# A change to a kernel

A Trainium2 kernel in Tile for eight cores. Each change is traced through the code before it is run; then its result is given, and at the end why.

## The inputs

From the reference program:

~~~python
kernel_name = 'mk_macaron_d2_jaxref_r4_27bbb6'
~~~

The reference program's inputs, by name, type and shape, before any split over the cores:

~~~text
L0_attn_x: bfloat16 [4, 1024, 256]
L0_attn_W: bfloat16 [32, 256]
L0_attn_b: bfloat16 [32]
L0_ffn_w_gate: bfloat16 [704, 256]
L0_ffn_w_up: bfloat16 [704, 256]
L0_ffn_w_down: bfloat16 [256, 704]
L1_attn_w_attn: bfloat16 [768, 256]
L1_attn_b_attn: bfloat16 [768]
L1_attn_w_proj: bfloat16 [256, 256]
L1_attn_b_proj: bfloat16 [256]
L1_ffn_gate_w: bfloat16 [256, 8]
L1_ffn_gate_b: bfloat16 [8]
L1_ffn_sw1: bfloat16 [1, 256, 512]
L1_ffn_sb1: bfloat16 [1, 512]
L1_ffn_sw2: bfloat16 [1, 256, 256]
L1_ffn_sb2: bfloat16 [1, 256]
L1_ffn_rw1: bfloat16 [8, 256, 512]
L1_ffn_rb1: bfloat16 [8, 512]
L1_ffn_rw2: bfloat16 [8, 256, 256]
L1_ffn_rb2: bfloat16 [8, 256]
~~~

## The kernel

This version passes the check below. Parts that the changes do not touch are left out, as marked.

~~~python
from contextlib import ExitStack
import numpy as np
import concourse.bass as bass
from concourse import mybir
from concourse.libnrt import (
    TRN2_NUM_CORES_PER_NODE,
    PhysicalAddress,
    get_dma_mask_from_physical,
    logical_to_physical_core_id,
)
BF = mybir.dt.bfloat16
F16 = mybir.dt.float16
F32 = mybir.dt.float32
I32 = mybir.dt.int32
AF = mybir.ActivationFunctionType
ALU = mybir.AluOpType
AX = mybir.AxisListType
NODE = TRN2_NUM_CORES_PER_NODE
GROUP = [list(range(8))]
BN = 44
WSC = 256.0
XSC = 16.0
HSC = 4.0
def input_shard_spec():
    return {
        "L0_attn_x": (("core_a", "core_b"), None, None),
        "L0_ffn_w_down": (("core_a", "core_b", "hbm"), None),
    }
def _arms():
    same = all(
        logical_to_physical_core_id(i, 0, trn_type="TRN2")
        == logical_to_physical_core_id(i, 1, trn_type="TRN2")
        for i in range(NODE)
    )
    return NODE if same else 4 * NODE
def _route(arm, rank):
    base = arm.logical - arm.logical % 8
    dst = logical_to_physical_core_id(base + rank, arm.node_id_4, trn_type="TRN2")
    pa = PhysicalAddress.from_phys(dst)
    mask = get_dma_mask_from_physical(int(arm) % NODE, dst)
    return pa, mask
def kernel(tc, ins, outs):
    nc = tc.nc
    with ExitStack() as st:
        _Kernel(tc, nc, ins, outs[0], st).run()
class _Kernel:
    def __init__(self, tc, nc, ins, out, st):
        self.rot = 0
        self.tc, self.nc, self.ins, self.out = tc, nc, ins, out
        self.keep = st.enter_context(tc.tile_pool(name="keep", bufs=1))
        self.st = st
        self.dram = st.enter_context(tc.tile_pool(name="dr", bufs=1, space=bass.MemoryType.DRAM))
    def weave(self, tasks):
        done, live = set(), [list(t) for t in tasks]
        while live:
            for t in list(live):
                if not set(t[2]) <= done:
                    continue
# ... lines 59 to 63 left out
                except StopIteration:
                    live.remove(t)
                    done.add(t[0])
    def big(self, name="big"):
        return self.psum.tile([128, 2, 512], F32, name=name, tag="big", bufs=2)
    def cv(self, name="cv"):
        return self.psum.tile([128, 2, 512], F32, name=name, tag="cv", bufs=1)
    def any3(self, name):
        self.rot = (self.rot + 1) % 3
        return self.cv(name) if self.rot == 2 else self.big(name)
    def sm(self, shape=(128, 512), dt=F32, name="sm"):
        return self.psum.tile(list(shape), dt, name=name, tag="sm", bufs=self.nsm)
    def w(self, shape, dt, tag, bufs=2):
        return self.work.tile(list(shape), dt, name=tag, tag=tag, bufs=bufs)
    def k(self, shape, dt, name):
        return self.keep.tile(list(shape), dt, name=name)
    def phase(self, name):
        s = ExitStack()
        self.nsm = 4 if name == "a" else 2
        self.psum = s.enter_context(self.tc.tile_pool(
            name="ps" + name, bufs=2, space=bass.MemoryType.PSUM, reuse_waits="tile"))
        self.kp = s.enter_context(self.tc.tile_pool(name="kp" + name, bufs=1, reuse_waits="tile"))
        self.work = s.enter_context(self.tc.tile_pool(name="wk" + name, bufs=2, reuse_waits="tile"))
        return s
    def kk(self, shape, dt, name):
        return self.kp.tile(list(shape), dt, name=name)
    def load(self):
        nc, ins = self.nc, self.ins
        warm = self.k([1, 8], F32, "warm")
        nc.vector.memset(warm[:], 0.0)
        nc.scalar.activation(warm[:], warm[:], AF.Silu)
        pid = nc.sync.partition_id()
        par = pid % 2
        x = ins["L0_attn_x"]
        self.xin = self.kk([128, 4, 256], BF, "xin")
        wg = ins["L0_ffn_w_gate"][:, :].rearrange("(b j) k -> j b k", j=16)
        wu = ins["L0_ffn_w_up"][:, :].rearrange("(b j) k -> j b k", j=16)
        self.wgu_raw = self.kk([88, 2, 256], BF, "wgu_raw")
        for m, src in enumerate((wg, wu)):
            for i in range(2):
                nc.sync.dma_start(
                    out=self.wgu_raw[i * 44:(i + 1) * 44, m, :],
                    in_=src[bass.ds(pid * 2 + i, 1), :, :].rearrange("o b k -> (o b) k"),
                )
        self.wd_raw = self.kk([128, 176], BF, "wd_raw")
        for a in range(4):
            nc.scalar.dma_start(
                out=self.wd_raw[a * 32:(a + 1) * 32, :],
                in_=ins["L0_ffn_w_down"][:, a * 176:(a + 1) * 176],
            )
        nc.sync.dma_start(
            out=self.xin[:, 0:2, :], in_=x[0, bass.ds(par * 256, 256), :].rearrange("(t p) c -> p t c", p=128)
        )
        nc.sync.dma_start(
            out=self.xin[:, 2:4, :], in_=x[0, bass.ds(768 - par * 256, 256), :].rearrange("(t p) c -> p t c", p=128)
        )
        ident = np.eye(128, dtype=np.float32)
        kk = np.arange(128)[:, None]
        qq = np.arange(128)[None, :]
        mask = ((kk <= qq) & ~((qq % 2 == 1) & (kk == qq - 1))).astype(np.float32)
        flags = np.zeros((2, 128, 4), np.float32)
        for p in range(2):
            flags[p, :, 0] = p
            flags[p, :, 1] = 1 - p
        sel = np.zeros((128, 1024), np.float32)
        for e in range(8):
            sel[e, e * 128:(e + 1) * 128] = 1
        bones = np.zeros((128, 4), np.float32)
        for h in range(4):
            bones[h * 32:h * 32 + 16, h] = 1
        tab = nc.inline_tensor(np.concatenate([ident, mask, bones], 1), name="tab_const")
        ftab = nc.inline_tensor(flags, name="flag_const")
        stab = nc.inline_tensor(sel[:8], name="sel_const")
        tabs = self.kk([128, 260], F32, "tabs")
        nc.scalar.dma_start(out=tabs[:], in_=tab[:, :])
        self.flags = self.k([128, 4], F32, "flags")
        nc.sync.dma_start(
            out=self.flags[:], in_=ftab[bass.ds(par, 1), :, :].rearrange("o p c -> (o p) c")
        )
        self.par, self.npar = self.flags[:, 0:1], self.flags[:, 1:2]
        self.idf = tabs[:, 0:128]
        self.id16 = self.k([128, 128], F16, "id16")
        self.idb = self.k([128, 128], BF, "idb")
        self.mask = self.k([128, 128], BF, "mask")
        self.bones = self.k([128, 4], F16, "bones")
        nc.vector.tensor_copy(self.id16[:], tabs[:, 0:128])
        nc.gpsimd.tensor_copy(self.idb[:], tabs[:, 0:128])
        nc.gpsimd.tensor_copy(self.mask[:], tabs[:, 128:256])
        nc.gpsimd.tensor_copy(self.bones[:], tabs[:, 256:260])
        self.ones = self.k([1, 512], BF, "ones")
        nc.vector.memset(self.ones[:], 1.0)
        self.zrow = self.k([1, 128], BF, "zrow")
        nc.vector.memset(self.zrow[:], 0.0)
        self.nhalf = self.k([128, 8], F32, "nhalf")
        nc.vector.memset(self.nhalf[:], -0.5)
        self.sel = self.k([8, 8, 128], F16, "sel")
        nc.gpsimd.dma_start(out=self.sel[:].rearrange("p a b -> p (a b)"), in_=stab[:, :])
        self.cw_raw = self.kk([32, 256], BF, "cw_raw")
        nc.scalar.dma_start(out=self.cw_raw[:], in_=ins["L0_attn_W"][:, :])
        self.cb = self.k([1, 32], BF, "cb")
        nc.scalar.dma_start(out=self.cb[:], in_=ins["L0_attn_b"][:].unsqueeze(0))
        self.gw = self.k([128, 2, 8], BF, "gw")
# ... lines 166 to 176 left out
        ba = ins["L1_attn_b_attn"]
        nc.sync.dma_start(
            out=self.bpad[:, :, :, 0:16],
            in_=ba[0:512].rearrange("(o g h d) -> o g h d", o=1, g=8, h=4),
        )
        self.bv = self.k([128, 2], BF, "bv")
        nc.sync.dma_start(out=self.bv[:], in_=ba[512:768].rearrange("(c p) -> p c", p=128))
        self.bp = self.k([1, 256], BF, "bp")
        nc.sync.dma_start(out=self.bp[:], in_=ins["L1_attn_b_proj"][:].unsqueeze(0))
        zero = self.kk([128, 324], F16, "zero")
        nc.vector.memset(zero[:], 0.0)
        self.band = []
        for t in range(2):
            b = self.dram.tile([2, 20736], F16, name=f"band{t}")
            nc.scalar.dma_start(out=b[:].rearrange("a (p n) -> (a p) n", n=324), in_=zero[:])
            self.band.append(b)
        self.res = self.k([128, 4, 256], F32, "res")
    def load_late(self):
        nc, ins = self.nc, self.ins
        gate = self.wdn[0:1, 0, 0:1]
        self.w1 = self.k([128, 9, 2, 512], BF, "w1")
# ... lines 198 to 210 left out
        nc.sync.dma_start(out=self.wp_raw[:], in_=ins["L1_attn_w_proj"][:, :].rearrange("(n p) c -> p n c", p=128))
    def ln_stats(self, srcs):
        nc = self.nc
        n = len(srcs)
        mv = self.w([128, n, 2], F32, f"lnmv{n}", 3)
        for i, s in enumerate(srcs):
            st = self.w([128, 6], F32, "lnst", 4)
            nc.vector.bn_stats(st[:], s)
            nc.vector.bn_aggr(mv[:, i], st[:])
        ve = self.w([128, n], F32, f"lnve{n}", 3)
        rs = self.w([128, n], F32, f"lnrs{n}", 3)
        nb = self.w([128, n], F32, f"lnnb{n}", 3)
        nc.gpsimd.tensor_scalar(ve[:], mv[:, :, 1], 1e-5, None, ALU.add)
        nc.gpsimd.tensor_tensor(rs[:], ve[:], self.nhalf[:, 0:n], ALU.pow)
        nc.vector.scalar_tensor_tensor(nb[:], mv[:, :, 0], -1.0, rs[:], ALU.mult, ALU.mult)
        return [(rs[:, i:i + 1], nb[:, i:i + 1]) for i in range(n)]
    def apply(self, dst, src, sb):
        self.nc.scalar.activation(dst, src, AF.Identity, scale=sb[0], bias=sb[1])
    def exp01(self, dst, src, shape):
        nc = self.nc
        t = self.w(shape, F32, f"ex_t{shape[1]}")
        d = self.w(shape, F32, f"ex_d{shape[1]}")
        nc.scalar.activation(t[:], src, AF.Tanh, scale=0.5)
        nc.vector.tensor_scalar(d[:], t[:], -1.0, 1.0, ALU.mult, ALU.add)
        nc.vector.reciprocal(d[:], d[:])
        nc.vector.scalar_tensor_tensor(dst, t[:], 1.0, d[:], ALU.add, ALU.mult)
    def quant(self, src, p, nb, out, tag, floor=1e-12, sc=1.0, nudge=False, veng=None, oeng=None, nt=1):
        nc = self.nc
        veng, oeng = veng or nc.vector, oeng or nc.vector
        def bc(a):
            return a.unsqueeze(1).to_broadcast([p, 16, nb])
# ... lines 242 to 252 left out
        def qt(dt, tg, bufs=2):
            if n <= 256:
                t = self.w([128, 256], dt, tg + "s", bufs)[:, 0:n]
            else:
                t = self.w([128, 704], dt, tg, bufs)[:, 0:n]
            return t.rearrange("p (a b) -> p a b", b=nb)
# ... lines 259 to 271 left out
        def split(a):
            return a if nt == 1 else a.rearrange("p j (t b) -> p j t b", t=nt)
# ... lines 274 to 283 left out
        pt = self.sm((128, 2, 2, 128), F16, "wt")
# ... lines 285 to 298 left out
    def ffn_weights_down(self):
# ... lines 300 to 313 left out
        pt = self.sm((128, 6, 32), F16, "wt")
# ... lines 315 to 321 left out
        with tc.collective(replica_groups=GROUP, shared_outs=[self.wdn[:]], sems=1) as cc:
# ... lines 323 to 326 left out
            cc.wait_inc(cc.sems[0], 16, acquire=[self.wdn[:]])
    def ffn_in(self, src, res):
        nc = self.nc
        (sb,) = self.ln_stats([src])
# ... lines 331 to 335 left out
        pt = self.sm((128, 2, 128), F16, "fxt")
# ... lines 337 to 342 left out
        res.append(xt)
    def ffn_out(self, res, src, dst):
        nc = self.nc
        xt = res[0]
# ... lines 347 to 369 left out
        pt = self.sm((128, 6, 128), F16, "fht")
# ... lines 371 to 385 left out
        nc.vector.scalar_tensor_tensor(dst, po[:], 0.5 / (WSC * HSC), src, ALU.mult, ALU.add)
    def ffn(self, src, dst):
        res = []
        yield from self.ffn_in(src, res)
        yield
        yield from self.ffn_out(res, src, dst)
    def conv_setup(self):
        nc = self.nc
        pt = self.sm((128, 2, 32), BF, "cwt")
        for kc in range(2):
            nc.tensor.transpose(pt[:, kc, :], self.cw_raw[:, kc * 128:(kc + 1) * 128], self.idb[0:32, 0:32])
        self.cwT = self.k([128, 2, 32], BF, "cwT")
        nc.vector.tensor_copy(self.cwT[:], pt[:])
        self.cxn = self.kk([128, 4, 256], F16, "cxn")
        self.halo = self.kk([32, 2, 256], F16, "halo")
    def conv_ln(self, t):
        (sb,) = self.ln_stats([self.res[:, t, :]])
        self.apply(self.cxn[:, t, :], self.res[:, t, :], sb)
        yield
# ... lines 405 to 423 left out
    def conv(self, half):
        nc = self.nc
        xn = self.cxn
        ts = (2 * half, 2 * half + 1)
        pt = self.sm((128, 2, 2, 128), F16, "cxt")
# ... lines 429 to 431 left out
        xT = self.w([128, 2, 2, 128], F16, "cxT")
        nc.scalar.copy(xT[:], pt[:])
        yield
        pl = self.sm((128, 2, 32), F32, "cpl")[:]
# ... lines 436 to 439 left out
        mx = self.w([128, 2], F32, "cmx")
        nc.vector.tensor_reduce(mx[:], pl, op=ALU.max, axis=AX.X)
        lg = self.w([128, 2, 32], F32, "clg")
# ... lines 443 to 446 left out
        sm = self.w([128, 2], F32, "csm")
        nc.vector.tensor_reduce(sm[:], ex[:], op=ALU.add, axis=AX.X)
        rc = self.w([128, 2], F32, "crc")
        nc.vector.reciprocal(rc[:], sm[:])
        wt = self.w([128, 2, 32], F16, "cw")
        nc.vector.tensor_tensor(wt[:], ex[:], rc[:].unsqueeze(2).to_broadcast([128, 2, 32]), ALU.mult)
        b = self.band[half]
        nc.sync.dma_start(out=b[:, 0:128 * 161].rearrange("t (l c) -> l t c", c=161)[:, :, 0:32], in_=wt[:])
        yield
        bd = self.w([128, 2, 160], F16, "cband")
        nc.sync.dma_start(out=bd[:], in_=b[:, 0:128 * 160].rearrange("t (l c) -> l t c", c=160))
        yield
        yield
        pt = self.sm((128, 2, 2, 128), F16, "cbt")
        bT = self.w([128, 2, 2, 128], F16, "cbT")
        for i in range(2):
            nc.tensor.transpose(pt[:, i, 0, :], bd[:, i, 0:128], self.id16[:])
            nc.tensor.transpose(pt[0:32, i, 1, :], bd[:, i, 128:160], self.id16[:])
        nc.scalar.copy(bT[:, :, 0, :], pt[:, :, 0, :])
        nc.vector.tensor_copy(bT[0:32, :, 1, :], pt[0:32, :, 1, :])
        yield
        for i, t in enumerate(ts):
            po = self.sm((128, 256), F32, "cpo")
            nxt = self.halo[:, half, :] if i else xn[0:32, t + 1, :]
            nc.tensor.matmul(po[:], bT[:, i, 0, :], xn[:, t, :], start=True, stop=False)
            nc.tensor.matmul(po[:], bT[0:32, i, 1, :], nxt, start=False, stop=True)
            nc.vector.tensor_tensor(self.res[:, t, :], po[:], self.res[:, t, :], ALU.add)
    def moe_setup(self):
        nc = self.nc
        pt = self.sm((128, 36), BF, "b1t")
        nc.tensor.transpose(pt[:], self.b1_raw[:], self.idb[0:36, 0:36])
        self.b1 = self.k([128, 36], F32, "b1")
        nc.vector.tensor_copy(self.b1[:], pt[:])
    def route(self, ts, xT, cwT):
        nc = self.nc
        n = len(ts)
        sb = self.ln_stats([self.res[:, t, :] for t in ts])
        c1 = self.cv("mt")
        pl = c1[:, 1, 0:n * 8].rearrange("p (t e) -> p t e", t=n)
        for i, t in enumerate(ts):
            xf = self.w([128, 256], F32, "mxf")
            self.apply(xf[:], self.res[:, t, :], sb[i])
            xh = self.w([128, 2, 256], F16, "mxh")
            nc.vector.tensor_copy(xh[:, 0, :], xf[:])
            nc.vector.tensor_tensor(xh[:, 1, :], xf[:], xh[:, 0, :], ALU.subtract)
            pt = self.big("mtt")[:].bitcast(F16)[:, 0, 0:512].rearrange("p (i c t) -> p i c t", i=2, c=2)
            for k in range(2):
                for kc in range(2):
                    nc.tensor.transpose(pt[:, k, kc, :], xh[:, k, kc * 128:(kc + 1) * 128], self.id16[:])
            xl = self.w([128, 2, 128], F16, "mxl")
            nc.scalar.copy(xT[:, :, i * 128:(i + 1) * 128], pt[:, 0])
            nc.vector.tensor_copy(xl[:], pt[:, 1])
            for kc in range(2):
                nc.tensor.matmul(pl[:, i], xT[:, kc, i * 128:(i + 1) * 128], self.gw[:, kc, :], start=kc == 0, stop=False)
                nc.tensor.matmul(pl[:, i], xl[:, kc, :], self.gw[:, kc, :], start=False, stop=False)
            nc.tensor.matmul(pl[:, i], self.ones[:, 0:128], self.gb[:], start=False, stop=True)
        lg = self.w([128, 4, 8], F32, "mlg")[:, 0:n]
        nc.vector.tensor_copy(lg, pl)
        top = self.w([128, 4, 8], F32, "mtop")[:, 0:n]
        for i in range(n):
            nc.vector.max(top[:, i], lg[:, i])
        ls = self.w([128, 4, 8], F32, "mls")[:, 0:n]
        nc.vector.tensor_tensor(ls, lg, top[:, :, 0:1].to_broadcast([128, n, 8]), ALU.subtract)
        ex = self.w([128, 4, 8], F32, "mex")[:, 0:n]
        self.exp01(ex.rearrange("p t e -> p (t e)"), ls.rearrange("p t e -> p (t e)"), [128, n * 8])
        sm = self.w([128, 4], F32, "msm")[:, 0:n]
        nc.vector.tensor_reduce(sm, ex, op=ALU.add, axis=AX.X)
        rc = self.w([128, 4], F32, "mrc")[:, 0:n]
        nc.vector.reciprocal(rc, sm)
        cwm = self.w([128, 4, 8], F32, "mcwm")[:, 0:n]
        nc.vector.tensor_tensor(cwm, lg, top[:, :, 1:2].to_broadcast([128, n, 8]), ALU.is_ge)
        nc.vector.tensor_tensor(ex, ex, rc.unsqueeze(2).to_broadcast([128, n, 8]), ALU.mult)
        cw = self.w([128, 4, 8], F16, "mcw")[:, 0:n]
        nc.vector.tensor_tensor(cw, cwm, ex, ALU.mult)
        pc = c1[:].bitcast(F16)[0:8, 0, 0:n * 128]
        for i in range(n):
            nc.tensor.transpose(pc[:, i * 128:(i + 1) * 128], cw[:, i], self.id16[:])
        nc.vector.tensor_copy(cwT[0:8], pc)
    def moe(self, ts, final, dst):
        nc = self.nc
        n = len(ts)
        N = n * 128
        xT = self.w([128, 2, 512], F16, "mxT", 2)[:, :, 0:N]
        cwT = self.w([9, 512], F16, "mcwT", 2)[:, 0:N]
        nc.gpsimd.memset(cwT, 1.0)
        self.route(ts, xT, cwT)
        na = (n + 1) // 2
        acc = [self.sm((128, 2, 256), F32, "macc") for _ in range(na)]
        for a in acc:
            nc.tensor.matmul(
                a[:].rearrange("p a b -> p (a b)"), self.zrow[:], self.ones[:], start=True, stop=False
            )
        for e in (8, 0, 1, 2, 3, 4, 5, 6, 7):
            h = self.w([128, 2, 512], F16, "mh", 3)
            hs = h if e == 8 else self.w([128, 2, 512], F16, "mhs", 3)
            for j in range(2):
                ps = self.any3("mab")
                for m in range(2):
                    f0 = m * 256 + j * 128
                    for kc in range(2):
                        nc.tensor.matmul(
                            ps[:, m, 0:N], self.w1[:, e, kc, f0:f0 + 128], xT[:, kc, :], start=kc == 0, stop=kc == 1
                        )
                sa = self.w([128, 512], F16, "msa", 4)[:, 0:N]
                nc.scalar.activation(sa, ps[:, 0, 0:N], AF.Silu, bias=self.b1[:, e * 4 + j:e * 4 + j + 1])
                nc.vector.scalar_tensor_tensor(
                    h[:, j, 0:N], ps[:, 1, 0:N], self.b1[:, e * 4 + 2 + j:e * 4 + 3 + j], sa, ALU.add, ALU.mult
                )
                if e < 8:
                    nc.gpsimd.tensor_tensor(hs[:, j, 0:N], h[:, j, 0:N], cbs[:, e, 0:N], ALU.mult)
            if e == 8:
                cbs = self.w([128, 8, 512], F16, "mcbs", 1)
                for g in range(4):
                    pb = self.any3("mcb")
                    for i in range(2):
                        nc.tensor.matmul(
                            pb[:, i, 0:N], self.sel[:, 2 * g + i, :], cwT[0:8, :], start=True, stop=True
                        )
                    nc.scalar.copy(cbs[:, 2 * g:2 * g + 2, 0:N], pb[:, :, 0:N])
            for i in range(n):
                for j in range(2):
                    nc.tensor.matmul(
                        acc[i // 2][:, i % 2, :], hs[:, j, i * 128:(i + 1) * 128], self.w2[:, e, j, :],
                        start=False, stop=False,
                    )
        for i in range(n):
            nc.tensor.matmul(
                acc[i // 2][:, i % 2, :], cwT[:, i * 128:(i + 1) * 128], self.b2[:], start=False, stop=i % 2 == 1,
            )
        for i, t in enumerate(ts):
            nc.vector.scalar_tensor_tensor(
                dst[:, t, :], acc[i // 2][:, i % 2, :], 0.5, self.res[:, t, :], ALU.mult, ALU.add
            )
    def attn_setup(self):
        nc = self.nc
        self.wqk = self.k([128, 2, 8, 128], BF, "wqk")
        nc.gpsimd.memset(self.wqk[:], 0.0)
        self.wv = self.k([128, 2, 256], BF, "wv")
        self.wp = self.k([128, 2, 256], BF, "wp")
        for kc in range(2):
            for i in range(3):
                pt = self.sm((128, 2, 128), BF, "wat")
                for s in range(2):
                    nc.tensor.transpose(pt[:, s, :], self.wa_raw[:, 2 * i + s, kc * 128:(kc + 1) * 128], self.idb[:])
                if i < 2:
                    for s in range(2):
# ... lines 593 to 595 left out
                        )
                else:
                    nc.vector.tensor_copy(self.wv[:, kc, :], pt[:].rearrange("p a b -> p (a b)"))
            pt = self.sm((128, 2, 128), BF, "wat")
            for s in range(2):
                nc.tensor.transpose(pt[:, s, :], self.wp_raw[:, s, kc * 128:(kc + 1) * 128], self.idb[:])
            nc.vector.tensor_copy(self.wp[:, kc, :], pt[:].rearrange("p a b -> p (a b)"))
        self.vaf = self.k([128, 2176], BF, "va")
        nc.gpsimd.memset(self.vaf[:].bitcast(I32), 0x3F803F80)
        self.va = self.vaf[:].rearrange("p (a b c) -> p a b c", a=8, b=16)
        pt = self.sm((128, 8), F32, "wab")
        for g in range(8):
            nc.tensor.matmul(
                pt[:, g:g + 1], self.bpad[:, g].rearrange("p h d -> p (h d)"), self.ones[:, 0:1], start=True, stop=True
            )
        self.bqk = self.k([128, 8], F32, "bqk")
        nc.vector.tensor_copy(self.bqk[:], pt[:])
        bvb = self.k([128, 2, 128], BF, "bvb")
        nc.vector.tensor_copy(bvb[:], self.bv[:].unsqueeze(2).to_broadcast([128, 2, 128]))
        po = self.sm((128, 256), F32, "wpb")
        nc.tensor.matmul(po[:], self.ones[:, 0:128], self.bp[:], start=True, stop=False)
        for kc in range(2):
            nc.tensor.matmul(po[:], bvb[:, kc, :], self.wp[:, kc, :], start=False, stop=kc == 1)
        self.bpb = self.k([128, 256], F32, "bpb")
        nc.vector.tensor_copy(self.bpb[:], po[:])
    def proj_qk(self, dst, g8, xT, n):
        nc = self.nc
        ps = self.any3("qk")
        for kc in range(2):
            nc.tensor.matmul(ps[:, 0, 0:n], self.wqk[:, kc, g8, :], xT[:, kc, :], start=kc == 0, stop=kc == 1)
        nc.vector.tensor_scalar(dst, ps[:, 0, 0:n], self.bqk[:, g8:g8 + 1], None, ALU.add)
    def proj_v(self, slot, xT):
        nc = self.nc
        ps = self.any3("v")
        for kc in range(2):
            nc.tensor.matmul(ps[:, 0, 0:256], xT[:, kc, :], self.wv[:, kc, :], start=kc == 0, stop=kc == 1)
        nc.vector.tensor_copy(self.va[:, slot, :, 0:16], ps[:, 0, 0:256].rearrange("p (h d) -> p h d", d=16))
    def attention(self):
        nc, tc = self.nc, self.tc
        xT = self.kk([128, 2, 512], F16, "axT")
        sb = self.ln_stats([self.res[:, t, :] for t in range(4)])
        for t in range(4):
            xn = self.w([128, 256], F16, "axn")
            self.apply(xn[:], self.res[:, t, :], sb[t])
            pt = self.sm((128, 2, 128), F16, "axt")
            for kc in range(2):
                nc.tensor.transpose(pt[:, kc, :], xn[:, kc * 128:(kc + 1) * 128], self.id16[:])
            nc.scalar.copy(xT[:, :, t * 128:(t + 1) * 128], pt[:])
        peer = self.kk([128, 2, 512], F16, "apeer")
        with tc.collective(replica_groups=GROUP, shared_outs=[peer[:]], sems=1, stream="pair") as cc:
            for arm in tc.SwitchCoreId([mybir.EngineType.Pool], n=_arms()):
                pa, m = _route(arm, (arm.logical % 8) ^ 1)
                cc.remote_dma(
                    peer[:].rearrange("p a b -> p (a b)"), xT[:].rearrange("p a b -> p (a b)"),
                    remote_sem=cc.sems[0], pid=pa.pnc, routing_id=pa.rid, dma_engine_mask=m,
                )
                cc.wait_inc(cc.sems[0], bin(m).count("1"), acquire=[peer[:]])
        q = self.kk([128, 4, 512], F16, "aq")
        kx = self.kk([128, 4, 1024], F16, "ak")
        for g in range(4):
            self.proj_qk(q[:, g, :], g, xT[:], 512)
            self.proj_qk(kx[:, g, 0:512], 4 + g, xT[:], 512)
        for t in range(4):
            self.proj_v(t, xT[:, :, t * 128:(t + 1) * 128])
        pk = self.kk([128, 2, 512], F16, "apk")
        tmp = self.w([128, 2, 256], F16, "atmp", 1)
        nc.vector.tensor_copy(pk[:, :, 0:256], peer[:, :, 0:256])
        nc.vector.tensor_scalar(tmp[:], peer[:, :, 0:256], self.par, None, ALU.mult)
        nc.vector.scalar_tensor_tensor(pk[:, :, 256:512], peer[:, :, 256:512], self.npar, tmp[:], ALU.mult, ALU.add)
        for g in range(4):
            self.proj_qk(kx[:, g, 512:1024], 4 + g, pk[:], 512)
        for t in range(4):
            self.proj_v(4 + t, pk[:, :, t * 128:(t + 1) * 128])
        qx = self.kk([128, 4, 256], F16, "aqx")
        tm2 = self.w([128, 4, 256], F16, "atm2", 1)
        nc.vector.tensor_scalar(tm2[:], q[:, :, 0:256], self.par, None, ALU.mult)
        nc.vector.scalar_tensor_tensor(qx[:], q[:, :, 256:512], self.npar, tm2[:], ALU.mult, ALU.add)
        y = self.kk([128, 4, 4, 4, 16], F16, "ay")
        for t in range(4):
            nc.gpsimd.tensor_tensor(self.res[:, t, :], self.res[:, t, :], self.bpb[:], ALU.add)
        slots = (
            (q, 0, 0, 0, True),
            (q, 256, 256, 2, True),
            (q, 256, 0, 2, False),
            (q, 256, 512, 2, False),
            (qx, 0, 768, 4, False),
        )
        yps = {}
        def open_group(g):
            yp = self.sm((128, 6, 4, 17), F32, "yp")
            nc.tensor.matmul(
                yp[:].rearrange("p t h d -> p (t h d)"), self.zrow[:], self.ones[:, 0:408], start=True, stop=False
            )
            yps[g] = yp
        def score(g, which):
            yp = yps[g]
            for si in which:
                qt, q0, k0, yt, diag = slots[si]
                for hp in range(2):
                    ps = self.any3("s")
                    for i in range(2):
                        r = (hp * 2 + i) * 32
                        nc.tensor.matmul(
                            ps[:, i, 0:256], kx[r:r + 32, g, k0:k0 + 128], qt[r:r + 32, g, q0:q0 + 256],
                            start=True, stop=True,
                        )
                        if diag:
                            nc.tensor.matmul(
                                ps[:, i, 256:384], kx[r:r + 32, g, k0 + 128:k0 + 256],
                                qt[r:r + 32, g, q0 + 128:q0 + 256], start=True, stop=True,
                            )
                        else:
                            nc.tensor.matmul(
                                ps[:, i, 256:512], kx[r:r + 32, g, k0 + 128:k0 + 256],
                                qt[r:r + 32, g, q0:q0 + 256], start=True, stop=True,
                            )
                    n = 384 if diag else 512
                    p = self.w([128, 2, 512], BF, "ap", 4)
                    nc.scalar.activation(p[:, :, 0:n], ps[:, :, 0:n], AF.Exp, scale=0.25)
                    if diag:
                        pm = p[:].rearrange("p h (b q) -> p h b q", q=128)[:, :, 0:3:2, :]
                        mb = self.mask[:].unsqueeze(1).to_broadcast([128, 2, 128])
                        for i in range(2):
                            nc.vector.tensor_tensor(pm[:, i], pm[:, i], mb, ALU.mult)
                    for i in range(2):
                        h = hp * 2 + i
                        parts = ((0, 0, 0), (0, 1, 128), (1, 1, 256)) if diag else (
                            (0, 0, 0), (0, 1, 128), (1, 0, 256), (1, 1, 384))
                        for kt, qi, c in parts:
                            fin = si == 4 and h == 3 and kt == 1 and qi == 1
                            nc.tensor.matmul(
                                yp[:, yt + qi, h, :], p[:, i, c:c + 128], self.va[:, k0 // 128 + kt, g * 4 + h, :],
                                start=False, stop=fin,
                            )
        def close(g):
            yp = yps[g]
            yc = self.w([128, 4, 4, 17], F32, "yc")
            yx = self.w([128, 2, 4, 17], F32, "yx")
            nc.vector.tensor_copy(yx[:], yp[:, 4:6])
            nc.vector.scalar_tensor_tensor(yc[:, 0:2], yx[:], self.par, yp[:, 0:2], ALU.mult, ALU.add)
            nc.vector.scalar_tensor_tensor(yc[:, 2:4], yx[:], self.npar, yp[:, 2:4], ALU.mult, ALU.add)
            rc = self.w([128, 4, 4], F32, "yrc")
            nc.vector.reciprocal(rc[:], yc[:, :, :, 16])
            nc.vector.tensor_tensor(
                y[:, :, g], yc[:, :, :, 0:16], rc[:].unsqueeze(3).to_broadcast([128, 4, 4, 16]), ALU.mult
            )
        open_group(0)
        score(0, (0, 1, 2))
        open_group(1)
        score(1, (0, 1, 2))
        score(0, (3, 4))
        close(0)
        score(1, (3, 4))
        close(1)
        for g in (2, 3):
            open_group(g)
            score(g, (0, 1, 2, 3, 4))
            close(g)
        for t in range(4):
            pt = self.sm((128, 2, 128), F16, "yt")
            yf = y[:, t].rearrange("p g h d -> p (g h d)")
            for kc in range(2):
                nc.tensor.transpose(pt[:, kc, :], yf[:, kc * 128:(kc + 1) * 128], self.id16[:])
            yT = self.w([128, 2, 128], F16, "yT")
            nc.vector.tensor_copy(yT[:], pt[:])
            po = self.sm((128, 256), F32, "ypo")
            for kc in range(2):
                nc.tensor.matmul(po[:], yT[:, kc, :], self.wp[:, kc, :], start=kc == 0, stop=kc == 1)
            nc.vector.tensor_tensor(self.res[:, t, :], po[:], self.res[:, t, :], ALU.add)
    def run(self):
        nc, tc = self.nc, self.tc
        ph = self.phase("a")
        self.load()
        x, r = self.xin, self.res
        xa = [[] for _ in range(4)]
        self.weave([("w", self.ffn_weights(), (), 0), ("d", self.ffn_weights_down(), (), 1)]
                   + [(f"x{t}", self.ffn_in(x[:, t, :], xa[t]), (), 2 + i) for i, t in enumerate((0, 2, 1, 3))])
        self.load_late()
        self.conv_setup()
        def late():
            yield
            self.moe_setup()
            self.attn_setup()
        tasks = []
        for i, t in enumerate((0, 2, 1, 3)):
            tasks.append((f"f{t}", self.ffn_out(xa[t], x[:, t, :], r[:, t, :]), (), i))
        for t in (0, 2, 1, 3):
            tasks.append((f"l{t}", self.conv_ln(t), (f"f{t}",), 0))
        tasks.append(("swap", self.halo_swap(), ("l0", "l2"), 0))
        tasks.append(("c0", self.conv(0), ("l0", "l1", "swap"), 0))
        tasks.append(("c1", self.conv(1), ("l2", "l3", "swap"), 0))
        for t in range(4):
            tasks.append((f"g{t}", self.ffn(r[:, t, :], r[:, t, :]), (f"c{t // 2}",), t % 2))
        tasks.append(("late", late(), ("c1",), 6))
        self.weave(tasks)
        ph.close()
        ph = self.phase("b")
        self.moe((0, 1, 2, 3), False, r)
        self.attention()
        self.ob = self.kk([128, 4, 256], BF, "ob")
        gat = self.kk([128, 8, 4, 256], BF, "gat")
        nc.gpsimd.memset(gat[:].rearrange("p a b c -> p (a b c)").bitcast(F32), 0.0)
        self.moe((0, 1, 2, 3), True, self.ob)
        with tc.collective(replica_groups=GROUP, shared_outs=[gat[:]], sems=1, stream="fin") as cc:
            for arm in tc.SwitchCoreId([mybir.EngineType.Pool], n=_arms()):
                rank = arm.logical % 8
                pa, m = _route(arm, 0)
                cc.remote_dma(
                    gat[:, rank].rearrange("p a b -> p (a b)"), self.ob[:].rearrange("p a b -> p (a b)"),
                    remote_sem=cc.sems[0], pid=pa.pnc, routing_id=pa.rid, dma_engine_mask=m,
                )
                if rank == 0:
                    tot = 0
                    base = arm.logical - arm.logical % 8
                    me = int(arm) % NODE
                    for r in range(8):
                        src = logical_to_physical_core_id(base + r, arm.node_id_4, trn_type="TRN2")
                        tot += bin(get_dma_mask_from_physical(src, me)).count("1")
                    cc.wait_inc(cc.sems[0], tot, acquire=[gat[:]])
        for r in range(8):
            b, par = r // 2, r % 2
            for half, start in ((0, par * 256), (1, 768 - par * 256)):
                eng = nc.sync if half == 0 else nc.scalar
                eng.dma_start(
                    out=self.out[b, start:start + 256, :].rearrange("(t p) c -> p t c", p=128),
                    in_=gat[:, r, half * 2:half * 2 + 2, :],
                )
        ph.close()
~~~

## The check

Each version is built for the chip and then run in the instruction-level simulator with its race detector on. The run must end, and the outputs must be finite and agree with the reference within bounds. A version can fail by a data race, a semaphore race, a deadlock, NaN or inf, wrong values, a read of memory that it has not written, or a refusal by the build. The simulator fills memory that was never written with NaN and refuses most reads of bytes that still belong to an earlier tile. Tile gives a tile its slot at its first write; tiles of one tag take their slots in the order in which the code first writes them, while other ready work may be reordered; a deadlock over slots is found when the kernel is built. The race detector takes semaphore waits and drains, with what follows from them, as order. Queue order serves between TensorE's matmuls and transposes, except in the row-tile case below; on another engine it does not order a compute instruction's write after an earlier compute instruction's read, whatever the distance. It also counts as data races, when nothing orders them, two engines on one PSUM bank and 32-partition quadrant, reads included; two matmuls from different row tiles of one tiling mode into one bank and quadrant; and two Pool instructions in which different Q7 cores both read or both write the same 16 partitions, the cores being counted from each operand's start partition. A wait on an engine's compute instruction covers its earlier compute instructions. Most reads of SBUF or PSUM bytes last written under another tensor's name are refused, padding included.

## Change 1, to the kernel above

~~~diff
--- before.py
+++ after.py
@@ -46,6 +46,7 @@
 class _Kernel:
     def __init__(self, tc, nc, ins, out, st):
         self.rot = 0
+        self.flip = False
         self.tc, self.nc, self.ins, self.out = tc, nc, ins, out
         self.keep = st.enter_context(tc.tile_pool(name="keep", bufs=1))
         self.st = st
@@ -94,6 +95,7 @@
         nc.scalar.activation(warm[:], warm[:], AF.Silu)
         pid = nc.sync.partition_id()
         par = pid % 2
+        self.parreg = par
         x = ins["L0_attn_x"]
         self.xin = self.kk([128, 4, 256], BF, "xin")
         wg = ins["L0_ffn_w_gate"][:, :].rearrange("(b j) k -> j b k", j=16)
@@ -134,7 +136,7 @@
         tab = nc.inline_tensor(np.concatenate([ident, mask, bones], 1), name="tab_const")
         ftab = nc.inline_tensor(flags, name="flag_const")
         stab = nc.inline_tensor(sel[:8], name="sel_const")
-        tabs = self.kk([128, 260], F32, "tabs")
+        tabs = self.k([128, 260], F32, "tabs")
         nc.scalar.dma_start(out=tabs[:], in_=tab[:, :])
         self.flags = self.k([128, 4], F32, "flags")
         nc.sync.dma_start(
@@ -145,15 +147,16 @@
         self.id16 = self.k([128, 128], F16, "id16")
         self.idb = self.k([128, 128], BF, "idb")
         self.mask = self.k([128, 128], BF, "mask")
-        self.bones = self.k([128, 4], F16, "bones")
+        self.bones = self.k([128, 4], BF, "bones")
         nc.vector.tensor_copy(self.id16[:], tabs[:, 0:128])
         nc.gpsimd.tensor_copy(self.idb[:], tabs[:, 0:128])
         nc.gpsimd.tensor_copy(self.mask[:], tabs[:, 128:256])
         nc.gpsimd.tensor_copy(self.bones[:], tabs[:, 256:260])
         self.ones = self.k([1, 512], BF, "ones")
         nc.vector.memset(self.ones[:], 1.0)
-        self.zrow = self.k([1, 128], BF, "zrow")
-        nc.vector.memset(self.zrow[:], 0.0)
+        self.zmat = self.k([128, 128], BF, "zmat")
+        nc.vector.memset(self.zmat[:], 0.0)
+        self.zrow = self.zmat[0:1, :]
         self.nhalf = self.k([128, 8], F32, "nhalf")
         nc.vector.memset(self.nhalf[:], -0.5)
         self.sel = self.k([8, 8, 128], F16, "sel")
@@ -477,15 +480,15 @@
         nc.tensor.transpose(pt[:], self.b1_raw[:], self.idb[0:36, 0:36])
         self.b1 = self.k([128, 36], F32, "b1")
         nc.vector.tensor_copy(self.b1[:], pt[:])
-    def route(self, ts, xT, cwT):
+    def route_x(self, ts, xT, acc):
         nc = self.nc
         n = len(ts)
-        sb = self.ln_stats([self.res[:, t, :] for t in ts])
-        c1 = self.cv("mt")
-        pl = c1[:, 1, 0:n * 8].rearrange("p (t e) -> p t e", t=n)
+        pl = self.cv("mt")[:, 1, 0:n * 8].rearrange("p (t e) -> p t e", t=n)
+        lg = self.w([128, 4, 8], F32, "mlg")[:, 0:n]
         for i, t in enumerate(ts):
+            (sb,) = self.ln_stats([self.res[:, t, :]])
             xf = self.w([128, 256], F32, "mxf")
-            self.apply(xf[:], self.res[:, t, :], sb[i])
+            self.apply(xf[:], self.res[:, t, :], sb)
             xh = self.w([128, 2, 256], F16, "mxh")
             nc.vector.tensor_copy(xh[:, 0, :], xf[:])
             nc.vector.tensor_tensor(xh[:, 1, :], xf[:], xh[:, 0, :], ALU.subtract)
@@ -493,15 +496,21 @@
             for k in range(2):
                 for kc in range(2):
                     nc.tensor.transpose(pt[:, k, kc, :], xh[:, k, kc * 128:(kc + 1) * 128], self.id16[:])
-            xl = self.w([128, 2, 128], F16, "mxl")
+            xl = self.w([128, 2, 128], F16, "mxl", 4)
             nc.scalar.copy(xT[:, :, i * 128:(i + 1) * 128], pt[:, 0])
             nc.vector.tensor_copy(xl[:], pt[:, 1])
+            for _ in range(3):
+                nc.tensor.matmul(
+                    acc[0][:].rearrange("p a b -> p (a b)"), self.zmat[:], self.w1[:, 8, 0, :], start=False, stop=False
+                )
             for kc in range(2):
                 nc.tensor.matmul(pl[:, i], xT[:, kc, i * 128:(i + 1) * 128], self.gw[:, kc, :], start=kc == 0, stop=False)
                 nc.tensor.matmul(pl[:, i], xl[:, kc, :], self.gw[:, kc, :], start=False, stop=False)
             nc.tensor.matmul(pl[:, i], self.ones[:, 0:128], self.gb[:], start=False, stop=True)
-        lg = self.w([128, 4, 8], F32, "mlg")[:, 0:n]
         nc.vector.tensor_copy(lg, pl)
+        return lg
+    def route_w(self, lg, n):
+        nc = self.nc
         top = self.w([128, 4, 8], F32, "mtop")[:, 0:n]
         for i in range(n):
             nc.vector.max(top[:, i], lg[:, i])
@@ -518,10 +527,7 @@
         nc.vector.tensor_tensor(ex, ex, rc.unsqueeze(2).to_broadcast([128, n, 8]), ALU.mult)
         cw = self.w([128, 4, 8], F16, "mcw")[:, 0:n]
         nc.vector.tensor_tensor(cw, cwm, ex, ALU.mult)
-        pc = c1[:].bitcast(F16)[0:8, 0, 0:n * 128]
-        for i in range(n):
-            nc.tensor.transpose(pc[:, i * 128:(i + 1) * 128], cw[:, i], self.id16[:])
-        nc.vector.tensor_copy(cwT[0:8], pc)
+        return cw
     def moe(self, ts, final, dst):
         nc = self.nc
         n = len(ts)
@@ -529,13 +535,14 @@
         xT = self.w([128, 2, 512], F16, "mxT", 2)[:, :, 0:N]
         cwT = self.w([9, 512], F16, "mcwT", 2)[:, 0:N]
         nc.gpsimd.memset(cwT, 1.0)
-        self.route(ts, xT, cwT)
         na = (n + 1) // 2
         acc = [self.sm((128, 2, 256), F32, "macc") for _ in range(na)]
         for a in acc:
             nc.tensor.matmul(
-                a[:].rearrange("p a b -> p (a b)"), self.zrow[:], self.ones[:], start=True, stop=False
-            )
+                a[:].rearrange("p a b -> p (a b)"), self.zrow, self.ones[:], start=True, stop=False
+            )
+        lg = self.route_x(ts, xT, acc)
+        cw = self.route_w(lg, n)
         for e in (8, 0, 1, 2, 3, 4, 5, 6, 7):
             h = self.w([128, 2, 512], F16, "mh", 3)
             hs = h if e == 8 else self.w([128, 2, 512], F16, "mhs", 3)
@@ -556,6 +563,10 @@
                     nc.gpsimd.tensor_tensor(hs[:, j, 0:N], h[:, j, 0:N], cbs[:, e, 0:N], ALU.mult)
             if e == 8:
                 cbs = self.w([128, 8, 512], F16, "mcbs", 1)
+                pc = self.any3("mct")[:].bitcast(F16)[0:8, 0, 0:n * 128]
+                for i in range(n):
+                    nc.tensor.transpose(pc[:, i * 128:(i + 1) * 128], cw[:, i], self.id16[:])
+                nc.vector.tensor_copy(cwT[0:8], pc)
                 for g in range(4):
                     pb = self.any3("mcb")
                     for i in range(2):
@@ -623,7 +634,11 @@
         ps = self.any3("qk")
         for kc in range(2):
             nc.tensor.matmul(ps[:, 0, 0:n], self.wqk[:, kc, g8, :], xT[:, kc, :], start=kc == 0, stop=kc == 1)
-        nc.vector.tensor_scalar(dst, ps[:, 0, 0:n], self.bqk[:, g8:g8 + 1], None, ALU.add)
+        self.flip = not self.flip
+        if self.flip:
+            nc.vector.tensor_scalar(dst, ps[:, 0, 0:n], self.bqk[:, g8:g8 + 1], None, ALU.add)
+        else:
+            nc.scalar.activation(dst, ps[:, 0, 0:n], AF.Identity, bias=self.bqk[:, g8:g8 + 1])
     def proj_v(self, slot, xT):
         nc = self.nc
         ps = self.any3("v")
@@ -652,24 +667,27 @@
                 cc.wait_inc(cc.sems[0], bin(m).count("1"), acquire=[peer[:]])
         q = self.kk([128, 4, 512], F16, "aq")
         kx = self.kk([128, 4, 1024], F16, "ak")
-        for g in range(4):
+        qx = self.kk([128, 4, 256], F16, "aqx")
+        pk = self.kk([128, 2, 512], F16, "apk")
+        sq = self.kk([128, 12, 512], BF, "asq")
+        def own(g):
             self.proj_qk(q[:, g, :], g, xT[:], 512)
             self.proj_qk(kx[:, g, 0:512], 4 + g, xT[:], 512)
-        for t in range(4):
-            self.proj_v(t, xT[:, :, t * 128:(t + 1) * 128])
-        pk = self.kk([128, 2, 512], F16, "apk")
-        tmp = self.w([128, 2, 256], F16, "atmp", 1)
-        nc.vector.tensor_copy(pk[:, :, 0:256], peer[:, :, 0:256])
-        nc.vector.tensor_scalar(tmp[:], peer[:, :, 0:256], self.par, None, ALU.mult)
-        nc.vector.scalar_tensor_tensor(pk[:, :, 256:512], peer[:, :, 256:512], self.npar, tmp[:], ALU.mult, ALU.add)
-        for g in range(4):
+            nc.gpsimd.tensor_tensor(sq[:, g], q[:, g, :], q[:, g, :], ALU.mult)
+            nc.gpsimd.tensor_tensor(sq[:, 4 + g], kx[:, g, 0:512], kx[:, g, 0:512], ALU.mult)
+        def other(g):
             self.proj_qk(kx[:, g, 512:1024], 4 + g, pk[:], 512)
-        for t in range(4):
-            self.proj_v(4 + t, pk[:, :, t * 128:(t + 1) * 128])
-        qx = self.kk([128, 4, 256], F16, "aqx")
-        tm2 = self.w([128, 4, 256], F16, "atm2", 1)
-        nc.vector.tensor_scalar(tm2[:], q[:, :, 0:256], self.par, None, ALU.mult)
-        nc.vector.scalar_tensor_tensor(qx[:], q[:, :, 256:512], self.npar, tm2[:], ALU.mult, ALU.add)
+            nc.gpsimd.tensor_tensor(sq[:, 8 + g], kx[:, g, 512:1024], kx[:, g, 512:1024], ALU.mult)
+            tm2 = self.w([128, 256], F16, "atm2", 2)
+            nc.vector.tensor_scalar(tm2[:], q[:, g, 0:256], self.par, None, ALU.mult)
+            nc.vector.scalar_tensor_tensor(qx[:, g, :], q[:, g, 256:512], self.npar, tm2[:], ALU.mult, ALU.add)
+        def blend():
+            tmp = self.w([128, 2, 256], F16, "atmp", 1)
+            nc.vector.tensor_copy(pk[:, :, 0:256], peer[:, :, 0:256])
+            nc.vector.tensor_scalar(tmp[:], peer[:, :, 0:256], self.par, None, ALU.mult)
+            nc.vector.scalar_tensor_tensor(
+                pk[:, :, 256:512], peer[:, :, 256:512], self.npar, tmp[:], ALU.mult, ALU.add
+            )
         y = self.kk([128, 4, 4, 4, 16], F16, "ay")
         for t in range(4):
             nc.gpsimd.tensor_tensor(self.res[:, t, :], self.res[:, t, :], self.bpb[:], ALU.add)
@@ -684,7 +702,7 @@
         def open_group(g):
             yp = self.sm((128, 6, 4, 17), F32, "yp")
             nc.tensor.matmul(
-                yp[:].rearrange("p t h d -> p (t h d)"), self.zrow[:], self.ones[:, 0:408], start=True, stop=False
+                yp[:].rearrange("p t h d -> p (t h d)"), self.zrow, self.ones[:, 0:408], start=True, stop=False
             )
             yps[g] = yp
         def score(g, which):
@@ -739,18 +757,37 @@
             nc.vector.tensor_tensor(
                 y[:, :, g], yc[:, :, :, 0:16], rc[:].unsqueeze(3).to_broadcast([128, 4, 4, 16]), ALU.mult
             )
+        own(0)
+        for t in range(4):
+            self.proj_v(t, xT[:, :, t * 128:(t + 1) * 128])
         open_group(0)
         score(0, (0, 1, 2))
+        own(1)
         open_group(1)
         score(1, (0, 1, 2))
+        blend()
+        other(0)
+        for t in range(4):
+            self.proj_v(4 + t, pk[:, :, t * 128:(t + 1) * 128])
         score(0, (3, 4))
         close(0)
+        other(1)
+        own(2)
+        other(2)
         score(1, (3, 4))
         close(1)
-        for g in (2, 3):
-            open_group(g)
-            score(g, (0, 1, 2, 3, 4))
-            close(g)
+        own(3)
+        other(3)
+        open_group(2)
+        score(2, (0, 1, 2, 3, 4))
+        close(2)
+        bad = self.guard(sq)
+        open_group(3)
+        score(3, (0, 1, 2, 3, 4))
+        close(3)
+        flag = nc.values_load(bad[0:1, 0:1], min_val=0, max_val=1)
+        with tc.If(flag != 0):
+            self.safe_attention(q, kx, y)
         for t in range(4):
             pt = self.sm((128, 2, 128), F16, "yt")
             yf = y[:, t].rearrange("p g h d -> p (g h d)")
@@ -762,6 +799,71 @@
             for kc in range(2):
                 nc.tensor.matmul(po[:], yT[:, kc, :], self.wp[:, kc, :], start=kc == 0, stop=kc == 1)
             nc.vector.tensor_tensor(self.res[:, t, :], po[:], self.res[:, t, :], ALU.add)
+    def guard(self, sq):
+        nc = self.nc
+        gp = self.any3("gd")
+        gm = gp[:, 0, 0:192].rearrange("p (i t h) -> p i t h", i=12, t=4)
+        for i in range(12):
+            for t in range(4):
+                nc.tensor.matmul(gm[:, i, t], sq[:, i, t * 128:(t + 1) * 128], self.bones[:], start=True, stop=True)
+        mx = self.w([128, 2], F32, "gmx", 1)
+        nc.vector.tensor_reduce(mx[:, 0:1], gp[:, 0, 0:64], op=ALU.max, axis=AX.X)
+        nc.vector.tensor_reduce(mx[:, 1:2], gp[:, 0, 64:192], op=ALU.max, axis=AX.X)
+        for i in range(2):
+            nc.tensor.transpose(gp[0:1, 1, i * 128:(i + 1) * 128], mx[:, i:i + 1], self.idf)
+        m1 = self.w([1, 2], F32, "gm1", 1)
+        nc.vector.tensor_reduce(
+            m1[:], gp[0:1, 1, 0:256].rearrange("p (i t) -> p i t", i=2), op=ALU.max, axis=AX.X
+        )
+        pr = self.w([1, 1], F32, "gpr", 1)
+        nc.vector.tensor_tensor(pr[:], m1[:, 0:1], m1[:, 1:2], ALU.mult)
+        bad = self.w([1, 1], I32, "gbad", 1)
+        nc.vector.tensor_scalar(bad[:], pr[:], (4.0 * 75.0) ** 2, None, ALU.is_ge)
+        return bad
+    def safe_attention(self, q, kx, y):
+        nc = self.nc
+        low = np.arange(256)
+        causal = (low[None, :] <= low[:, None]) & ~((low[:, None] % 2 == 1) & (low[None, :] == low[:, None] - 1))
+        vis = np.zeros((2, 512, 1024), bool)
+        for p in range(2):
+            vis[p, 0:256, 0:256] = causal
+            vis[p, 256:512, 256:512] = causal
+            vis[p, 256:512, 0:256] = True
+            vis[p, 256:512, 512:768] = True
+            vis[p, (256 if p == 0 else 0):(512 if p == 0 else 256), 768:1024] = True
+        table = nc.inline_tensor(np.where(vis, 0, -1e30).astype(np.float32), name="vis_const")
+        for t in range(4):
+            mk = self.w([128, 1024], F32, "zmask", 1)
+            nc.sync.dma_start(
+                out=mk[:],
+                in_=table[bass.ds(self.parreg, 1), t * 128:(t + 1) * 128, :].rearrange("o p c -> (o p) c"),
+            )
+            for h in range(16):
+                g, r = h // 4, (h % 4) * 32
+                ps = self.big("zs")
+                for i in range(2):
+                    nc.tensor.matmul(
+                        ps[:, i, :], q[r:r + 32, g, t * 128:(t + 1) * 128], kx[r:r + 32, g, i * 512:(i + 1) * 512],
+                        start=True, stop=True,
+                    )
+                sc = self.w([128, 1024], F32, "zsc", 1)
+                nc.vector.tensor_tensor(sc[:], ps[:].rearrange("p a b -> p (a b)"), mk[:], ALU.add)
+                mx = self.w([128, 1], F32, "zmx", 2)
+                nc.vector.tensor_reduce(mx[:], sc[:], op=ALU.max, axis=AX.X)
+                nc.vector.tensor_scalar(mx[:], mx[:], -0.25, None, ALU.mult)
+                p = self.w([128, 1024], BF, "zp", 1)
+                nc.scalar.activation(p[:], sc[:], AF.Exp, scale=0.25, bias=mx[:])
+                pt = self.sm((128, 8, 128), BF, "zpt")
+                for c in range(8):
+                    nc.tensor.transpose(pt[:, c, :], p[:, c * 128:(c + 1) * 128], self.idb[:])
+                pT = self.w([128, 8, 128], BF, "zpT", 1)
+                nc.vector.tensor_copy(pT[:], pt[:])
+                yp = self.sm((128, 17), F32, "zy")
+                for c in range(8):
+                    nc.tensor.matmul(yp[:], pT[:, c, :], self.va[:, c, h, :], start=c == 0, stop=c == 7)
+                rc = self.w([128, 1], F32, "zrc", 2)
+                nc.vector.reciprocal(rc[:], yp[:, 16:17])
+                nc.vector.tensor_scalar(y[:, t, g, h % 4, :], yp[:, 0:16], rc[:], None, ALU.mult)
     def run(self):
         nc, tc = self.nc, self.tc
         ph = self.phase("a")
~~~

### Trace

1. Hunks in order.
 - `self.flip` is a Python toggle; `self.parreg = par` keeps SP's parity value.
 - `tabs` [128,260] F32 moves from `kp` to `keep`.
 - `bones` becomes BF. `zmat` [128,128] BF replaces `zrow`, which is now its row 0.
 - `route` splits into `route_x` (x transposes, logits in "cv", 3 dummy matmuls per tile into `acc[0]`) and `route_w` (vector work). "mxl" goes to 4 bufs.
 - `moe` opens `acc` before routing. The `cwT` transposes move into the `e == 8` trip, in an `any3` tile.
 - `proj_qk` alternates VectorE and ScalarE evacuation.
 - `attention` interleaves `own`, `other` and `blend`, adds `sq` [128,12,512] BF, `guard`, `values_load`, and `tc.If` around `safe_attention`.

2. `tabs`: `guard` reads `self.idf` in phase b. In `kp` it would have closed with phase a. `tabs` is now `self.k(...)`, written by `nc.scalar.dma_start(out=tabs[:], ...)` and never released before the end. The read is of live bytes under the same name.

3. `zmat`: the memset covers all 128x128. `self.zrow` is an AP, and both printed users drop the `[:]`. As stationary it is [1,128] against `self.ones[:]` [1,512], the former shape.

4. Could the dummy matmuls alter `acc[0]`? The opener has `start=True` over [128,512] F32, one whole bank and all four quadrants, writing 0 and setting every bit. Each dummy has `start=False`, zero weights, and moving operand `self.w1[:, 8, 0, :]` [128,512]; it adds 0 if `w1` is finite. Trip e=8 reads f0 = 0, 128, 256, 384 of the same slab, so all 512 columns are needed data already. The load itself is partly left out. The Trainium skill's PSUM page says a matmul without `first_mm` accumulates where the bit is set, so twelve dummies leave zeros.

5. PSUM slots in phase b: big 2x2 banks, cv 1x2, sm 2x1, in all 8. Does opening `acc` early jam anything? The two "macc" tiles take both sm slots; `route_x` uses only `cv` and `big`. In the second `moe` the sm slots wait for the last "yt"/"ypo" readers, all earlier and independent of `moe`. "mt" holds cv until `nc.vector.tensor_copy(lg, pl)`; the four "mtt" tiles rotate over two big slots, each freed by its ScalarE and VectorE copies. No cycle.

6. `pl` groups: for i=0..3, `start=kc == 0` clears bank 1's bits, but only after group i-1 ended, and data stays. The dummies sit in another bank. `lg` is read only by `route_w`, after the copy.

7. `cwT`: the Pool memset fills rows 0 to 8 with 1.0. In trip e=8, `pc` takes 8 rows x 512 F16 = 1024 bytes of one bank; four transposes write 128 columns each, then `tensor_copy(cwT[0:8], pc)`. The `pb` matmuls follow in code, and the b2 matmuls come last. Is `cbs` used in the e=8 body before it exists? That product is under `if e < 8`. Every new `any3` tile is read at once, so rotation proceeds.

8. `ln_stats` with one source uses tags "lnmv1" and the like, 3 bufs, each pair consumed immediately by `apply`. "mxl" has 4 bufs for 4 trips.

9. `proj_qk` on ScalarE: PSUM source, F16 SBUF destination, bias `bqk[:, g8:g8+1]`. Legal; out = in + bias, the same value.

10. Reordered attention. Reads against writers:
 - `score(0,(0,1,2))` needs q[0], kx[0] 0:512 and va 0..3: `own(0)` and four `proj_v` precede.
 - `score(1,(0,1,2))` needs `own(1)`, which precedes.
 - `score(0,(3,4))` needs kx 512:1024, qx[0] and va 4..7: `blend`, `other(0)` and the `proj_v(4 + t)` calls precede.
 - g=1 has `other(1)` before its slots 3 and 4; g=2 has `own(2)`, `other(2)`; g=3 has `own(3)`, `other(3)`.
 - `peer` is read only in `blend`, after `wait_inc(... acquire=[peer[:]])`.

 sm slots: yp0 and yp1 occupy both. `close(0)` frees the first and `close(1)` the second, then yp2 and yp3 follow. Nothing on sm is requested while two are open.

11. Pool work: `sq[:, g]` is F16 times F16 to BF, all SBUF from partition 0, so each Q7 core stays on its own 16 partitions. Pool may sit in the pair wait, but scores do not read `sq`, and `xT` is written by ScalarE, with Pool's share of `ln_stats` done before the send; the partner's send is not held by it.

12. `guard`: 12 x 4 x 4 = 192 columns. `sq` indices 0..3 hold q, 4..7 own k, 8..11 peer k; all are written by `other(3)`, before the call. Each matmul contracts 128 rows with `bones` BF [128,4], M=128, `start=True`; clearing bits keeps earlier columns. Reductions read 0:64 (4x16) and 64:192 (8x16). The transposes turn [128,1] F32 into [1,128] F32 in the tile's second bank, and dtypes match. `m1` reads only partition 0, which was written. `bad` is an I32 of 0 or 1, inside `min_val=0, max_val=1`.

13. Is the threshold sound? The product of squared norms under 300² bounds |q·k| under 300; times 0.25 is 75, and exp(75) is about 3.7e32. Sums over the visible keys stay below F32's limit. So an untaken branch is safe.

14. Taken branch. `ps` puts i=0 and i=1 in separate banks with one row tile r. A later h with another r reuses a big slot only after `sc`'s read. "zpt" is 8x128x2 = 2048 bytes, one bank; "zy" takes the other sm slot. `vis` for p=0 opens 768:1024 to rows 256:512, and `npar` adds yx to `yc[:, 2:4]`: they agree. For p=1 rows 0:256 open, matching `par`. The `causal` rule equals `mask`. `self.parreg` is used on `nc.sync`, where it was made. `y` is fully rewritten, all t, g and h.

15. Does the If leave an unsatisfied wait when skipped? Its body is one scheduled unit, and the waits are generated. `bad` is written on every path before the load, and `y` by `close` on every path. How the builder tracks slots through the If is not stated by the Trainium skill; no printed line breaks it.

16. Space: `sq` 12288, z tiles about 12.3 KB, "mxl" +1024, `atm2` -1024, `tabs` about 1 KB. The printed phase-b tiles come to roughly 53 KB `kp` and 65 KB work, plus perhaps 55 KB `keep`; well under 208 KiB, with `keep` only partly visible.

17. Weighing: no fault follows from a printed line. The riskiest new access is the runtime branch on `bad` with PSUM and `y` shared across it; `nc.values_load(bad[0:1, 0:1], ...)` after the full write, and `close(3)` before it, cover the data. The next riskiest is phase b's read of `idf`, closed by `tabs = self.k(...)`. The forecast is a pass, with remaining doubt on the branch's build.

Verdict before the run: it passes the check (chance of passing: 77 in 100).

### Result

The version passed the check.

## Why change 1 passed

A near version deadlocked:

~~~text
concourse.bass_interp.DeadlockException: Deadlock detected!
Tile axt_2731 (needed by I-2732, InstMatmult from kernel.py::657) is waiting for a slot of tag 'sm' of pool 'psb' (bufs=2); all of that tag's slots are held by axt_2719, axt_2725.
If the tiles on a line above must be live at the same time, raise bufs= for their tag or give some of them another tag.
Core 0, ins I-2249, BassTilePoolBoundary (release boundary of pool kpa) from kernel.py::893 deadlocked waiting for instruction I-4420, InstMatmult from kernel.py::813 to complete in instruction I-2249
[cut]
~~~

From that version to this one:

~~~diff
--- before.py
+++ after.py
@@ -137,5 +137,5 @@
         ftab = nc.inline_tensor(flags, name="flag_const")
         stab = nc.inline_tensor(sel[:8], name="sel_const")
-        tabs = self.kk([128, 260], F32, "tabs")
+        tabs = self.k([128, 260], F32, "tabs")
         nc.scalar.dma_start(out=tabs[:], in_=tab[:, :])
         self.flags = self.k([128, 4], F32, "flags")
~~~

The easiest place to break is `guard`. It runs after the phase-a `ph.close()`, yet `nc.tensor.transpose(gp[0:1, 1, i * 128:(i + 1) * 128], mx[:, i:i + 1], self.idf)` reads `self.idf`, a view of `tabs`. The line that keeps it right is `tabs = self.k([128, 260], F32, "tabs")`: pool `keep` is entered in `__init__` and stays open through phase b.

The near version differs only there, with `self.kk`, which allocates from pool `kpa`. The rule comes from Tile: a tile's release depends on all its accessors. The message shows it: I-2249, "release boundary of pool kpa", waits for I-4420, an `InstMatmult` from line 813, which the line numbers of the first diff place at `guard`'s transpose. Phase b's work lies between the two, and likely cannot pass the boundary because its pools reuse `kpa`'s space, so I-4420 is never reached. The line about `axt_2731` waiting for tag 'sm', held by `axt_2719` and `axt_2725`, is likely a consequence: the slot demand of `attention` is the same in both versions. With `tabs` in `keep`, the transpose still reads it, but the boundary of `kpa` no longer counts that reader.

On a chip. No chip run of this version is shown, and a pass in the simulator leaves that open.

The trace in hindsight. The forecast was right. Step 2 decided it: it named the new phase-b reader and the line `tabs = self.k(...)`. It spoke only of bytes that "would have closed with phase a"; the near run shows the actual form, a release boundary waiting for the late reader.

Step 11 is false in "Pool may sit in the pair wait": `cc.wait_inc` by default executes nothing and holds no engine; later accesses of `peer` wait, here in `blend`.

The pass settles step 15's doubt that the kernel with `tc.If` builds and ends. Whether the check took `safe_attention` is not shown, so step 14 stays reasoning. Step 16 rested partly on left-out `keep` tiles, and step 4 on a partly left-out load of `w1`; the pass bears both out.

To carry over. When an added instruction in a later phase reads a tile made in an earlier one, check which pool owns it: in a pool closed between the phases, the late reader can hold up that pool's release boundary and deadlock the work that leads to the reader.
